# A change to a kernel

A Trainium2 kernel in Tile. Each change is traced through the code before it is run; then its result is given, and at the end why.

## The inputs

From the reference program:

~~~python
kernel_name = 'mk_sandwich_d1_jaxref_r4_06d1b7'
~~~

The reference program's inputs, by name, type and shape:

~~~text
L0_attn_x: float32 [8, 512, 256]
L0_attn_in_proj_w: float32 [1024, 256]
L0_attn_conv_w: float32 [512, 1, 4]
L0_attn_conv_b: float32 [512]
L0_attn_x_proj_w: float32 [33, 512]
L0_attn_dt_proj_w: float32 [512, 1]
L0_attn_dt_proj_b: float32 [512]
L0_attn_A_log: float32 [512, 16]
L0_attn_D: float32 [512]
L0_attn_out_proj_w: float32 [256, 512]
L0_ffn_Wq: float32 [16, 256, 64]
L0_ffn_Wk: float32 [16, 256, 64]
L0_ffn_Wv: float32 [16, 8, 256, 64]
L0_ffn_Wo: float32 [16, 8, 64, 256]
L0_ffn_Wsel_v: float32 [16, 8, 256]
L0_ffn_Wsel_o: float32 [16, 8, 256]
L0_ffn_ln1_g: float32 [256]
L0_ffn_ln1_b: float32 [256]
L0_ffn_ln2_g: float32 [256]
L0_ffn_ln2_b: float32 [256]
L0_ffn_W1: float32 [256, 1024]
L0_ffn_b1: float32 [1024]
L0_ffn_W2: float32 [1024, 256]
L0_ffn_b2: float32 [256]
~~~

## The kernel

This version passes the check below.

~~~python
import heapq
from contextlib import ExitStack
import concourse.bass as bass
import concourse.tile as tile
from concourse import mybir
from concourse._compat import with_exitstack
from concourse.masks import make_identity
F32 = mybir.dt.float32
AF = mybir.ActivationFunctionType
ALU = mybir.AluOpType
AX = mybir.AxisListType
PSUM = bass.MemoryType.PSUM
P = 128
B, S, D = 8, 512, 256
ND = D // P
NT = S // P
DI, NS, KC = 512, 16, 4
NC = DI // P
NG = 2
H, HP, E, F = 16, 64, 8, 1024
NF = F // P
NROT, BASE = 32, 10000.0
EPS = 1e-5
X0 = 6.5
S0 = 0.99849881774
FAR = 1e30
STEP = 9.6
MANUAL = {mybir.EngineType.PE, mybir.EngineType.DVE, mybir.EngineType.Activation, mybir.EngineType.Pool}
CW, CB, DTB, DD, AL = 0, 4, 5, 6, 7
NCH = AL + NS
class _Norm:
    def __init__(self, nc, const, pool):
        self.nc, self.pool = nc, pool
        self.power = const.tile([P, NT], F32, name="minus_half")
        nc.gpsimd.memset(self.power, -0.5)
    def __call__(self, out, rows):
        nc, n = self.nc, len(rows)
        st = self.pool.tile([P, n, 6], F32, tag="ln_st", name="ln_st")
        mv = self.pool.tile([P, n, 2], F32, tag="ln_mv", name="ln_mv")
        rs = self.pool.tile([P, n], F32, tag="ln_rs", name="ln_rs")
        for i, r in enumerate(rows):
            nc.vector.bn_stats(st[:, i, :], r)
            nc.vector.bn_aggr(mv[:, i, :], st[:, i, :])
            yield 0.7
        nc.vector.tensor_scalar(rs, mv[:, :, 1], EPS, None, ALU.add)
        nc.gpsimd.tensor_tensor(rs, rs, self.power[:, :n], ALU.pow)
        yield 2.2
        for i, r in enumerate(rows):
            nc.vector.tensor_scalar(
                out[:, i, :], r, mv[:, i, 0:1], rs[:, i : i + 1], ALU.subtract, ALU.mult
            )
            yield 0.7
class _Order:
    def __init__(self):
        self.now, self.n, self.queue = 0.0, 0, []
    def pe(self, us):
        self.now += us
    def after(self, us, do):
        heapq.heappush(self.queue, (self.now + us, self.n, do))
        self.n += 1
    def start(self, parts, us=0.0):
        def go():
            wait = next(parts, None)
            if wait is not None:
                self.after(wait, go)
        self.after(us, go)
    def run(self, until=None):
        while self.queue and (self.queue[0][0] <= self.now if until is None else not until()):
            at, _, do = heapq.heappop(self.queue)
            self.now = max(self.now, at)
            do()
@with_exitstack
def kernel_body(
    ctx: ExitStack,
    tc: tile.TileContext,
    x: bass.AP,
    m_in: bass.AP,
    m_chan: bass.AP,
    m_x: bass.AP,
    m_dt: bass.AP,
    m_out: bass.AP,
    wqk: bass.AP,
    wv: bass.AP,
    wo: bass.AP,
    wsel: bass.AP,
    w1: bass.AP,
    b1: bass.AP,
    w2: bass.AP,
    rows: bass.AP,
    rope: bass.AP,
    turn: bass.AP,
    out: bass.AP,
):
    nc = tc.nc
    const = ctx.enter_context(tc.tile_pool(name="const", bufs=1))
    small = ctx.enter_context(tc.tile_pool(name="small", bufs=4))
    ident = const.tile([P, P], F32, name="ident")
    make_identity(nc, ident)
    norm = _Norm(nc, const, small)
    args = (x, m_in, m_chan, m_x, m_dt, m_out, wqk, wv, wo, wsel, w1, b1, w2, rows, rope, turn)
    _layers(tc, ident, norm, *args, out)
def _layers(
    tc, ident, norm, x, m_in, m_chan, m_x, m_dt, m_out, wqk, wv, wo, wsel, w1, b1, w2, rows, rope,
    turn, out,
):
    nc = tc.nc
    with ExitStack() as ctx:
        pool = lambda name, bufs, **kw: ctx.enter_context(tc.tile_pool(name=name, bufs=bufs, **kw))
        const = pool("const1", 1)
        wpool = pool("weights", 2)
        seq = pool("seq", 2)
        big = pool("big", 6)
        half = pool("half", 5)
        work = pool("work", 2)
        one = pool("one", 1)
        step = pool("step", 2)
        small = pool("small1", 4)
        psum = pool("psum", 3, space=PSUM)
        psum_a = pool("psum_a", 1, space=PSUM)
        x1_d = [tc.dram_tile([P, NT, D], F32, name=f"x1_d_{b}") for b in range(B)]
        go_d = [tc.dram_tile([H * E, S], F32, name=f"go_d_{b}") for b in range(B)]
        bc_d = [tc.dram_tile([2 * NS + 1, S], F32, name=f"bc_d_{b}") for b in range(B)]
        wqk_d = [tc.dram_tile([P, 2, ND, P], F32, name=f"wqk_d_{i}") for i in range(H // 2)]
        chan = const.tile([P, NC, NCH], F32, name="chan")
        nc.sync.dma_start(out=chan, in_=m_chan)
        w_x = const.tile([P, NC, 2 * NS + 1], F32, name="w_x")
        nc.sync.dma_start(out=w_x, in_=m_x)
        w_dt = const.tile([P, NC], F32, name="w_dt")
        nc.sync.dma_start(out=w_dt, in_=m_dt.rearrange("o (m p) -> p (o m)", p=P))
        decay = const.tile([P, NC, NS], F32, name="decay")
        nc.scalar.activation(decay, chan[:, :, AL : AL + NS], AF.Exp)
        nc.vector.tensor_scalar(decay, decay, -1.0, None, ALU.mult)
        w_sel = const.tile([P, ND, 2 * H * E], F32, name="w_sel")
        nc.sync.dma_start(out=w_sel, in_=wsel)
        angle = const.tile([P, 2, 1, S], F32, name="angle")
        nc.sync.dma_start(out=angle[:, :, 0, :], in_=rope)
        half_turn = const.tile([P, P], F32, name="half_turn")
        nc.sync.dma_start(out=half_turn, in_=turn)
        b1_t = const.tile([P, NF], F32, name="b1_t")
        nc.sync.dma_start(out=b1_t, in_=b1)
        rows_t = const.tile([P, 5, D], F32, name="rows_t")
        nc.sync.dma_start(
            out=rows_t.rearrange("p r d -> p (r d)"), in_=rows.to_broadcast([P, 5 * D])
        )
        g1, o1, g2, o2, b2_t = (rows_t[:, i : i + 1, :].to_broadcast([P, NT, D]) for i in range(5))
        order = const.tile([P, E], F32, name="order")
        for e in range(E):
            nc.gpsimd.memset(order[:, e : e + 1], float(E - e))
        def scale_queries():
            for i in range(H // 2):
                w = wpool.tile([P, 2, ND, P], F32, tag="wqk", name=f"wqk_s_{i}")
                nc.sync.dma_start(out=w, in_=wqk[i])
                nc.vector.tensor_scalar(w[:, 0], w[:, 0], HP**-0.5, None, ALU.mult)
                nc.sync.dma_start(out=wqk_d[i], in_=w)
        def banks(name):
            return psum.tile([P, 2, S], F32, tag="mm", name=name)
        def to_features(to, frm, name):
            ps = banks(f"ps_tr_{name}")
            for c in range(ND):
                for t in range(NT):
                    nc.tensor.transpose(ps[:, c, bass.ts(t, P)], frm[:, t, bass.ts(c, P)], ident)
            nc.scalar.copy(to, ps)
        das = [const.tile([P, NG, S], F32, name=f"da_{i}") for i in range(2)]
        for da in das:
            nc.gpsimd.memset(da[:, :, 0:1], 0.0)
        n = NT * 2 * H
        state = {}
        order_of = _Order()
        pe, after = order_of.pe, order_of.after
        def mamba(b):
            xin = big.tile([P, NT, D], F32, tag="big", name=f"xin_{b}")
            nc.sync.dma_start(out=xin, in_=x[b].rearrange("(t p) d -> p t d", p=P))
            xn = big.tile([P, NT, D], F32, tag="big", name=f"xn_m_{b}")
            yield 0.1
            yield from norm(xn, [xin[:, t, :] for t in range(NT)])
            xt = one.tile([P, ND, S], F32, tag="xt_m", name=f"xt_m_{b}")
            to_features(xt, xn, f"m_{b}")
            pe(1.05)
            yield 1.5
            def project(m):
                w = wpool.tile([P, ND, 2 * P], F32, tag="w_m", name=f"w_in_{b}_{m}")
                nc.sync.dma_start(out=w, in_=m_in[:, :, m * P : (m + 2) * P])
                ps = banks(f"ps_in_{b}_{m}")
                for i in range(2):
                    for c in range(ND):
                        nc.tensor.matmul(
                            ps[:, i, :], lhsT=w[:, c, bass.ts(i, P)], rhs=xt[:, c, :],
                            start=(c == 0), stop=(c == ND - 1),
                        )
                pe(3.42)
                return ps
            xc = one.tile([P, NC, S], F32, tag="xc", name=f"xc_{b}")
            raw = []
            for m in range(0, NC, 2):
                ps = project(m)
                raw.append(big.tile([P, 2, S], F32, tag="big", name=f"raw_{b}_{m}"))
                nc.scalar.copy(raw[-1], ps)
                yield 1.5
            for m in range(NC):
                src, to = raw[m // 2][:, m % 2, :], xc[:, m, :]
                tap = lambda k: chan[:, m, CW + k : CW + k + 1]
                nc.vector.tensor_scalar(
                    to, src, tap(KC - 1), chan[:, m, CB : CB + 1], ALU.mult, ALU.add
                )
                for k in range(KC - 1):
                    yield 0.8
                    late = KC - 1 - k
                    nc.vector.scalar_tensor_tensor(
                        to[:, late:], src[:, : S - late], tap(k), to[:, late:], ALU.mult, ALU.add
                    )
                yield 0.8
            nc.scalar.activation(xc, xc, AF.Silu)
            yield 4.0
            px = banks(f"ps_x_{b}")
            for m in range(NC):
                nc.tensor.matmul(
                    px[: 2 * NS + 1, 0, :], lhsT=w_x[:, m, :], rhs=xc[:, m, :],
                    start=(m == 0), stop=(m == NC - 1),
                )
            pe(3.42)
            bcd = half.tile([2 * NS + 1, S], F32, tag="half", name=f"bcd_{b}")
            nc.scalar.copy(bcd, px[: 2 * NS + 1, 0, :])
            nc.sync.dma_start(out=bc_d[b], in_=bcd)
            row = half.tile([P, S], F32, tag="half", name=f"row_{b}")
            nc.sync.dma_start(
                out=row, in_=bc_d[b][2 * NS : 2 * NS + 1, :].to_broadcast([P, S])
            )
            yield 8.0
            dt = one.tile([P, NC, S], F32, tag="dt", name=f"dt_{b}")
            dtx = one.tile([P, NC, S], F32, tag="dtx", name=f"dtx_{b}")
            us, lns = [], []
            for m in range(0, NC, 2):
                u = big.tile([P, 2, S], F32, tag="big", name=f"u_{b}_{m}")
                for i in range(2):
                    v = dict(scale=w_dt[:, m + i : m + i + 1], bias=chan[:, m + i, DTB : DTB + 1])
                    nc.scalar.activation(u[:, i, :], row, AF.Abs, **v)
                    nc.scalar.activation(dt[:, m + i, :], row, AF.Relu, **v)
                    yield 1.4
                nc.scalar.activation(u, u, AF.Exp, scale=-1.0)
                us.append(u)
                yield 1.1
            for m in range(0, NC, 2):
                lns.append(big.tile([P, 2, S], F32, tag="big", name=f"ln_{b}_{m}"))
                nc.scalar.activation(lns[-1], us[m // 2], AF.Ln, bias=1.0)
            yield 2.5
            for m in range(0, NC, 2):
                two, u, ln = slice(m, m + 2), us[m // 2], lns[m // 2]
                w = big.tile([P, 2, S], F32, tag="big", name=f"w_{b}_{m}")
                nc.vector.tensor_scalar(w, u, 1.0, 1.0, ALU.add, ALU.subtract)
                yield 1.2
                nc.vector.tensor_tensor(u, u, w, ALU.subtract)
                yield 1.2
                nc.vector.tensor_tensor(ln, ln, u, ALU.add)
                yield 1.2
                nc.vector.tensor_tensor(dt[:, two], dt[:, two], ln, ALU.add)
                yield 1.2
                nc.vector.tensor_tensor(dtx[:, two], dt[:, two], xc[:, two], ALU.mult)
                yield 1.2
                for i in range(2):
                    nc.scalar.mul(xc[:, m + i, :], xc[:, m + i, :], chan[:, m + i, DD : DD + 1])
            def decays(k):
                g, m = k // NC * NG, k % NC
                for j in range(NG):
                    nc.scalar.activation(
                        das[k % 2][:, j, 1:S], dt[:, m, 1:S], AF.Exp,
                        scale=decay[:, m, g + j : g + j + 1],
                    )
            def add(k, h, j):
                nc.gpsimd.dma_start(out=xc[:, k % NC, :], in_=h[:, j, :], accum_op=ALU.add)
            scanning.add(b)
            steps = NS // NG * NC
            decays(0)
            hs = {}
            for k in range(steps):
                g, m = k // NC * NG, k % NC
                if m == 0:
                    bt = step.tile([P, NG, S], F32, tag="bt", name=f"bt_{b}_{g}")
                    ct = step.tile([P, NG, S], F32, tag="ct", name=f"ct_{b}_{g}")
                    for to, r in ((bt, g), (ct, NS + g)):
                        nc.sync.dma_start(
                            out=to.rearrange("p n s -> p (n s)"),
                            in_=bc_d[b][r : r + NG, :].rearrange("n s -> (n s)").unsqueeze(0)
                            .to_broadcast([P, NG * S]),
                        )
                h = hs[k] = step.tile([P, NG, S], F32, tag="h", bufs=4, name=f"h_{b}_{k}")
                nc.vector.tensor_tensor(
                    h, bt, dtx[:, m : m + 1, :].to_broadcast([P, NG, S]), ALU.mult
                )
                if k:
                    add(k - 1, hs[k - 1], 0)
                if k > 1:
                    add(k - 2, hs.pop(k - 2), 1)
                yield STEP * 0.3
                flat = h.rearrange("p n s -> p (n s)")
                nc.vector.tensor_tensor_scan(
                    flat, das[k % 2].rearrange("p n s -> p (n s)"), flat, 0.0, ALU.mult, ALU.add
                )
                if k + 1 < steps:
                    decays(k + 1)
                yield STEP * 0.4
                nc.vector.tensor_tensor(h, h, ct, ALU.mult)
                yield STEP * 0.3
            add(steps - 1, hs[steps - 1], 0)
            add(steps - 2, hs[steps - 2], 1)
            add(steps - 1, hs[steps - 1], 1)
            sz = []
            for m in range(0, NC, 2):
                ps = project(NC + m)
                sz.append(big.tile([P, 2, S], F32, tag="big", name=f"sz_{b}_{m}"))
                nc.scalar.activation(sz[-1], ps, AF.Silu)
                yield 1.5
            xin = big.tile([P, NT, D], F32, tag="big", name=f"xin_1_{b}")
            nc.sync.dma_start(out=xin, in_=x[b].rearrange("(t p) d -> p t d", p=P))
            yield 3.0
            for m in range(0, NC, 2):
                nc.vector.tensor_tensor(xc[:, m : m + 2], xc[:, m : m + 2], sz[m // 2], ALU.mult)
                yield 1.3
            w = []
            for m in range(0, NC, 2):
                w.append(wpool.tile([P, 2, D], F32, tag="w_m", name=f"w_out_{b}_{m}"))
                nc.sync.dma_start(out=w[-1], in_=m_out[:, m : m + 2, :])
            po = banks(f"ps_out_{b}").rearrange("p a (t d) -> p (a t) d", d=D)
            for t in range(NT):
                for m in range(NC):
                    nc.tensor.matmul(
                        po[:, t, :], lhsT=xc[:, m, bass.ts(t, P)], rhs=w[m // 2][:, m % 2, :],
                        start=(m == 0), stop=(m == NC - 1),
                    )
                pe(1.71)
                if t == 1:
                    yield 0.0
            x1 = big.tile([P, NT, D], F32, tag="big", name=f"x1_{b}")
            nc.scalar.copy(x1, po)
            yield 1.2
            yield from norm(x1, [x1[:, t, :] for t in range(NT)])
            nc.vector.tensor_tensor(x1, x1, xin, ALU.add)
            nc.sync.dma_start(out=x1_d[b], in_=x1)
            yield 1.3
            xn = big.tile([P, NT, D], F32, tag="big", name=f"xn_{b}")
            yield from norm(xn, [x1[:, t, :] for t in range(NT)])
            yield 0.5
            xt = seq.tile([P, ND, S], F32, tag="xt", name=f"xt_{b}")
            to_features(xt, xn, f"g_{b}")
            pe(1.05)
            yield 2.0
            key = big.tile([P, n, E], F32, tag="big", name=f"key_{b}")
            s = big.tile([P, n, E], F32, tag="big", name=f"s_{b}")
            ps = banks(f"ps_sel_{b}")
            for t in range(NT):
                for c in range(ND):
                    nc.tensor.matmul(
                        ps[:, t // 2, bass.ts(t % 2, 2 * H * E)], lhsT=xt[:, c, bass.ts(t, P)],
                        rhs=w_sel[:, c, :], start=(c == 0), stop=(c == ND - 1),
                    )
            pe(3.42)
            flat = ps.rearrange("p a (n e) -> p (a n) e", e=E)
            nc.vector.tensor_scalar(key, flat, X0, None, ALU.min)
            nc.scalar.activation(s, flat, AF.Exp, scale=-1.0)
            yield 1.5
            nc.vector.tensor_scalar(s, s, 1.0, None, ALU.add)
            yield 1.2
            gv = seq.tile([P, NT, H, E], F32, tag="gv", name=f"gv_{b}")
            gt = half.tile([P, NT, H, E], F32, tag="half", name=f"gt_{b}")
            which = "p (t g h) e -> p t g h e"
            for g, to in ((0, gv), (1, gt)):
                mine = lambda tile: tile.rearrange(which, t=NT, g=2)[:, :, g]
                sg, kg = mine(s), mine(key)
                nc.vector.reciprocal(sg, sg)
                yield 3.3
                a = half.tile([P, NT, H, E], F32, tag="half", name=f"a_{b}_{g}")
                nc.vector.tensor_scalar(a, sg, S0, 0.0, ALU.subtract, ALU.max)
                yield 0.7
                nc.vector.scalar_tensor_tensor(kg, a, 16.0, kg, ALU.mult, ALU.add)
                yield 0.7
                for k in range(2):
                    hit = half.tile([P, NT, H, E], F32, tag="half", name=f"hit_{b}_{g}_{k}")
                    top = small.tile([P, NT, H], F32, tag="top", bufs=1, name=f"top_{b}_{g}_{k}")
                    wide = top.unsqueeze(3).to_broadcast([P, NT, H, E])
                    nc.vector.tensor_reduce(top, kg, AX.X, ALU.max)
                    yield 0.7
                    nc.vector.tensor_tensor(hit, kg, wide, ALU.is_equal)
                    yield 0.7
                    nc.vector.tensor_tensor(
                        hit, hit, order.unsqueeze(1).unsqueeze(1).to_broadcast([P, NT, H, E]),
                        ALU.mult,
                    )
                    yield 0.7
                    nc.vector.tensor_reduce(top, hit, AX.X, ALU.max)
                    yield 0.7
                    nc.vector.tensor_tensor(hit, hit, wide, ALU.is_equal)
                    yield 0.7
                    if k == 0:
                        nc.vector.scalar_tensor_tensor(kg, hit, -FAR, kg, ALU.mult, ALU.add)
                        yield 0.7
                        nc.vector.tensor_tensor(to, sg, hit, ALU.mult)
                    else:
                        nc.vector.tensor_tensor(hit, sg, hit, ALU.mult)
                        yield 0.7
                        nc.vector.tensor_tensor(to, to, hit, ALU.add)
                    yield 0.7
                if g == 0:
                    state[b] = xt, gv
            yield 1.0
            ps = banks(f"ps_go_{b}")
            for t in range(NT):
                nc.tensor.transpose(
                    ps[:, 0, bass.ts(t, P)], gt[:, t].rearrange("p h e -> p (h e)"), ident
                )
            pe(0.6)
            go = half.tile([P, S], F32, tag="half", name=f"go_{b}")
            nc.scalar.copy(go, ps[:, 0, :])
            nc.sync.dma_start(out=go_d[b], in_=go)
            gated.add(b)
        class Pair:
            def __init__(self, b, pair):
                self.b, self.pair, self.id = b, pair, f"{b}_{pair}"
                self.xt, self.gv = state[b]
                self.p, self.og = {}, {}
            def project(self):
                w = wpool.tile([P, 2, ND, P], F32, tag="wqk", name=f"wqk_{self.id}")
                nc.sync.dma_start(out=w, in_=wqk_d[self.pair])
                ps = banks(f"ps_qk_{self.id}")
                for i in range(2):
                    for c in range(ND):
                        nc.tensor.matmul(
                            ps[:, i, :], lhsT=w[:, i, c, :], rhs=self.xt[:, c, :],
                            start=(c == 0), stop=(c == ND - 1),
                        )
                pe(3.42)
                self.sin = work.tile([P, 2, S], F32, tag="p", name=f"sin_{self.id}")
                nc.vector.tensor_tensor(
                    self.sin, ps, angle[:, 1].to_broadcast([P, 2, S]), ALU.mult
                )
                self.qk = one.tile([P, 2, S], F32, tag="qk", name=f"qk_{self.id}")
                nc.vector.tensor_tensor(
                    self.qk, ps, angle[:, 0].to_broadcast([P, 2, S]), ALU.mult
                )
            def rotate(self):
                pr = banks(f"ps_turn_{self.id}")
                for i in range(2):
                    nc.tensor.matmul(
                        pr[:, i, :], lhsT=half_turn, rhs=self.sin[:, i, :], start=True, stop=True
                    )
                pe(1.71)
                nc.vector.tensor_tensor(self.qk, self.qk, pr, ALU.add)
            def scores(self, t):
                if t == 0:
                    self.pt = one.tile([P, 2, NT, S], F32, tag="pt", name=f"pt_{self.id}")
                ps = banks(f"ps_s_{self.id}_{t}")
                for j in range(2):
                    feats = slice(j * HP, j * HP + HP)
                    nc.tensor.matmul(
                        ps[:, j, :], lhsT=self.qk[feats, 0, bass.ts(t, P)], rhs=self.qk[feats, 1, :],
                        start=True, stop=True,
                    )
                pe(1.13)
                low = small.tile([P, 2], F32, tag="low", name=f"low_{self.id}_{t}")
                nc.vector.tensor_reduce(low, ps, AX.X, ALU.max, negate=True)
                p = self.p[t] = work.tile([P, 2, S], F32, tag="p", name=f"p_{self.id}_{t}")
                total = small.tile([P, 2], F32, tag="total", name=f"total_{self.id}_{t}")
                def exponentials():
                    for j in range(2):
                        nc.scalar.activation(
                            p[:, j, :], ps[:, j, :], AF.Exp, bias=low[:, j : j + 1],
                            accum_out=total[:, j : j + 1],
                        )
                def scaled():
                    nc.vector.reciprocal(total, total)
                    for j in range(2):
                        nc.scalar.mul(p[:, j, :], p[:, j, :], total[:, j : j + 1])
                after(1.3, exponentials)
                after(3.4, scaled)
            def turn_over(self, t):
                pp = banks(f"ps_pt_{self.id}_{t}")
                for j in range(2):
                    for i in range(NT):
                        nc.tensor.transpose(
                            pp[:, j, bass.ts(i, P)], self.p[t][:, j, bass.ts(i, P)], ident
                        )
                pe(1.05)
                nc.scalar.copy(
                    self.pt[:, :, :, bass.ts(t, P)], pp.rearrange("p j (i q) -> p j i q", q=P)
                )
            def values(self, k):
                if k == 0:
                    self.v = one.tile([P, 2, NT, HP], F32, tag="v", name=f"v_{self.id}")
                j, t = k // 2, k % 2 * 2
                if t == 0:
                    self.wv = wpool.tile([P, ND, E * HP], F32, tag="wv", name=f"wv_{self.id}_{j}")
                    nc.sync.dma_start(out=self.wv, in_=wv[2 * self.pair + j])
                ps = banks(f"ps_v_{self.id}_{k}")
                for i in range(2):
                    for c in range(ND):
                        nc.tensor.matmul(
                            ps[:, i, :], lhsT=self.xt[:, c, bass.ts(t + i, P)],
                            rhs=self.wv[:, c, :], start=(c == 0), stop=(c == ND - 1),
                        )
                pe(3.42)
                ve = work.tile([P, 2, E, HP], F32, tag="ve", name=f"ve_{self.id}_{k}")
                gate = self.gv[:, t : t + 2, 2 * self.pair + j, :]
                nc.vector.tensor_tensor(
                    ve, ps.rearrange("p a (e i) -> p a e i", i=HP),
                    gate.unsqueeze(3).to_broadcast([P, 2, E, HP]), ALU.mult,
                )
                nc.gpsimd.tensor_tensor(ve[:, :, 0:4], ve[:, :, 0:4], ve[:, :, 4:8], ALU.add)
                nc.gpsimd.tensor_tensor(ve[:, :, 0:2], ve[:, :, 0:2], ve[:, :, 2:4], ALU.add)
                nc.gpsimd.tensor_tensor(
                    self.v[:, j, t : t + 2, :], ve[:, :, 0], ve[:, :, 1], ALU.add
                )
            def attend(self):
                po = banks(f"ps_o_{self.id}")
                for t in range(NT):
                    for j in range(2):
                        nc.tensor.matmul(
                            po[j * HP : j * HP + HP, 0, :], lhsT=self.v[:, j, t, :],
                            rhs=self.pt[:, j, t, :], start=(t == 0), stop=(t == NT - 1),
                        )
                pe(4.4)
                self.o = one.tile([P, 1, S], F32, tag="o", name=f"o_{self.id}")
                nc.scalar.copy(self.o, po[:, 0:1, :])
                after(0.8, lambda: self.weigh(0))
                after(2.0, lambda: self.weigh(1))
            def weigh(self, q):
                gb = wpool.tile([P, 2, S], F32, tag="gb", name=f"gb_{self.id}_{q}")
                for j in range(2):
                    r = (2 * self.pair + j) * E + 2 * q
                    nc.sync.dma_start(
                        out=gb[j * HP : j * HP + HP].rearrange("p e s -> p (e s)"),
                        in_=go_d[self.b][r : r + 2, :].rearrange("e s -> (e s)")
                        .unsqueeze(0).to_broadcast([HP, 2 * S]),
                    )
                og = self.og[q] = work.tile([P, 2, S], F32, tag="og", name=f"og_{self.id}_{q}")
                nc.vector.tensor_tensor(og, self.o.to_broadcast([P, 2, S]), gb, ALU.mult)
            def add_output(self, k):
                if self.pair == 0 and k == 0:
                    sums[self.b] = psum_a.tile([P, ND, S], F32, tag="sum", name=f"ps_a_{self.b}")
                pa, q, i = sums[self.b], k // 2, k % 2
                if i == 0:
                    w = self.wo = wpool.tile(
                        [P, 2, D], F32, tag="wo", bufs=3, name=f"wo_{self.id}_{q}"
                    )
                    for j in range(2):
                        nc.sync.dma_start(
                            out=w[j * HP : j * HP + HP],
                            in_=wo[2 * self.pair + j][:, q, :].rearrange("(i p) d -> p i d", i=2),
                        )
                for c in range(ND):
                    nc.tensor.matmul(
                        pa[:, c, :], lhsT=self.wo[:, i, bass.ts(c, P)], rhs=self.og[q][:, i, :],
                        start=(self.pair == 0 and k == 0),
                        stop=(self.pair == H // 2 - 1 and k == E - 1),
                    )
                pe(1.71)
                if i == 1 and q + 2 < E // 2:
                    self.weigh(q + 2)
        def feed_forward(b, pa):
            xt, _ = state.pop(b)
            acc = big.tile([P, ND, S], F32, tag="big", name=f"acc_{b}")
            nc.vector.tensor_tensor(acc, xt, pa, ALU.add)
            yield 2.0
            while b + 2 < B and b + 2 not in scanning:
                yield 2.0
            ps = banks(f"ps_acc_{b}")
            ps = ps.rearrange("p a (t d) -> p (a t) d", d=D)
            for t in range(NT):
                for c in range(ND):
                    nc.tensor.transpose(ps[:, t, bass.ts(c, P)], acc[:, c, bass.ts(t, P)], ident)
            pe(1.05)
            y = big.tile([P, NT, D], F32, tag="big", name=f"y_{b}")
            nc.scalar.copy(y, ps)
            yield 2.0
            slow = 2.0
            for wait in norm(y, [y[:, t, :] for t in range(NT)]):
                yield wait * slow
            nc.vector.tensor_tensor(y, y, g1, ALU.mult)
            yield 1.3 * slow
            nc.vector.tensor_tensor(y, y, o1, ALU.add)
            yield 1.3 * slow
            yt = big.tile([P, ND, S], F32, tag="big", name=f"yt_{b}")
            to_features(yt, y, f"f_{b}")
            pe(1.05)
            yield 2.0
            nc.vector.tensor_tensor(y, y, b2_t, ALU.add)
            for k in range(2):
                w = big.tile([P, ND, F // 2], F32, tag="big", name=f"w1_{b}_{k}")
                nc.sync.dma_start(out=w, in_=w1[:, :, k * F // 2 : (k + 1) * F // 2])
                hid = []
                for f in range(0, NF // 2, 2):
                    ps = banks(f"ps_f1_{b}_{k}_{f}")
                    h = big.tile([P, 2, S], F32, tag="big", name=f"hid_{b}_{k}_{f}")
                    for i in range(2):
                        at = k * NF // 2 + f + i
                        for c in range(ND):
                            nc.tensor.matmul(
                                ps[:, i, :], lhsT=w[:, c, bass.ts(f + i, P)], rhs=yt[:, c, :],
                                start=(c == 0), stop=(c == ND - 1),
                            )
                        pe(1.71)
                        nc.scalar.activation(
                            h[:, i, :], ps[:, i, :], AF.Relu, bias=b1_t[:, at : at + 1]
                        )
                    hid.append(h)
                    yield 6.0
                w = big.tile([P, NF // 2, D], F32, tag="big", name=f"w2_{b}_{k}")
                nc.sync.dma_start(out=w, in_=w2[:, k * NF // 2 : (k + 1) * NF // 2, :])
                ps = banks(f"ps_f2_{b}_{k}").rearrange("p a (t d) -> p (a t) d", d=D)
                for t in range(NT):
                    for f in range(NF // 2):
                        nc.tensor.matmul(
                            ps[:, t, :], lhsT=hid[f // 2][:, f % 2, bass.ts(t, P)], rhs=w[:, f, :],
                            start=(f == 0), stop=(f == NF // 2 - 1),
                        )
                    pe(1.71)
                    if t == 1:
                        yield 0.0
                nc.vector.tensor_tensor(y, y, ps, ALU.add)
                yield 6.0
            z = big.tile([P, NT, D], F32, tag="big", name=f"z_{b}")
            x1 = big.tile([P, NT, D], F32, tag="big", name=f"x1_f_{b}")
            nc.sync.dma_start(out=x1, in_=x1_d[b])
            for wait in norm(z, [y[:, t, :] for t in range(NT)]):
                yield wait * slow
            nc.vector.tensor_tensor(z, z, g2, ALU.mult)
            yield 1.3 * slow
            nc.vector.tensor_tensor(z, z, o2, ALU.add)
            yield 1.3 * slow
            for wait in norm(z, [z[:, t, :] for t in range(NT)]):
                yield wait * slow
            nc.vector.tensor_tensor(z, z, x1, ALU.add)
            nc.sync.dma_start(out=out[b].rearrange("(t p) d -> p t d", p=P), in_=z)
        sums, gated, scanning = {}, set(), set()
        def ahead(n):
            for part in (
                n.project, "v0", n.rotate, 0, 1, "s0", "v1", "s1", 2, 3, "t0", "s2", "v2", "t1",
                "s3", 4, 5, "v3", "t2", 6, "t3", 7,
            ):
                if isinstance(part, int):
                    if last:
                        last.add_output(part)
                elif isinstance(part, str):
                    {"v": n.values, "s": n.scores, "t": n.turn_over}[part[0]](int(part[1]))
                else:
                    part()
                order_of.run()
        last = None
        with tc.manual_schedule(engines=MANUAL):
            order_of.start(mamba(0))
            order_of.run(lambda: 0 in gated)
            scale_queries()
            for b in range(B):
                if b + 1 < B:
                    order_of.start(mamba(b + 1))
                for pair in range(H // 2):
                    now = Pair(b, pair)
                    ahead(now)
                    if pair == 0 and b:
                        order_of.start(feed_forward(b - 1, sums[b - 1]))
                    now.attend()
                    order_of.run()
                    last = now
                if b + 1 < B:
                    order_of.run(lambda: b + 1 in state)
            order_of.run(lambda: 1 in last.og)
            for k in range(E):
                last.add_output(k)
                order_of.run()
            order_of.start(feed_forward(B - 1, sums[B - 1]))
            order_of.run(lambda: not order_of.queue)
def _constants(np):
    half = NROT // 2
    inv = np.float32(BASE) ** (-np.arange(half, dtype=np.float32) / np.float32(half))
    ang = inv[:, None] * np.arange(S, dtype=np.float32)[None, :]
    cos, sin = np.ones((HP, S), np.float32), np.zeros((HP, S), np.float32)
    cos[:NROT] = np.tile(np.cos(ang), (2, 1))
    sin[:NROT] = np.tile(np.sin(ang), (2, 1))
    rope = np.stack([np.tile(cos, (2, 1)), np.tile(sin, (2, 1))], 1)
    turn = np.zeros((P, P), np.float32)
    for h in range(2):
        for i in range(half):
            a, b = h * HP + i, h * HP + half + i
            turn[b, a] = -1.0
            turn[a, b] = 1.0
    return rope, turn
def _laid_out(np, v):
    v = {k: np.asarray(a) for k, a in v.items()}
    m = {k[len("L0_attn_"):]: a for k, a in v.items() if k.startswith("L0_attn_")}
    f = {k[len("L0_ffn_"):]: a for k, a in v.items() if k.startswith("L0_ffn_")}
    def blocks(a):
        return np.moveaxis(a.reshape(-1, P, *a.shape[1:]), 0, 1)
    chan = np.concatenate(
        [m["conv_w"][:, 0, :]] + [m[k][:, None] for k in ("conv_b", "dt_proj_b", "D")] + [m["A_log"]], 1
    )
    x_rows = np.concatenate([m["x_proj_w"][1:], m["x_proj_w"][:1]], 0)
    qk = np.stack([f["Wq"], f["Wk"]], 0).reshape(2, H // 2, 2, ND, P, HP)
    qk = qk.transpose(1, 4, 0, 3, 2, 5).reshape(H // 2, P, 2, ND, P)
    wv = f["Wv"].reshape(H, E, ND, P, HP).transpose(0, 3, 2, 1, 4).reshape(H, P, ND, E * HP)
    wo = f["Wo"].reshape(H, E // 2, P, D).transpose(0, 2, 1, 3)
    sel = np.stack([f["Wsel_v"], f["Wsel_o"]], 0).reshape(2 * H * E, D)
    rope, turn = _constants(np)
    return {
        "x": m["x"],
        "m_in": blocks(m["in_proj_w"].T),
        "m_chan": blocks(chan),
        "m_x": blocks(x_rows.T),
        "m_dt": m["dt_proj_w"].reshape(1, DI),
        "m_out": blocks(m["out_proj_w"].T),
        "wqk": qk,
        "wv": wv,
        "wo": wo,
        "wsel": blocks(sel.T),
        "w1": blocks(f["W1"]),
        "b1": blocks(f["b1"]),
        "w2": blocks(f["W2"]),
        "rows": np.concatenate([f[k] for k in ("ln1_g", "ln1_b", "ln2_g", "ln2_b", "b2")])[None],
        "rope": rope,
        "turn": turn,
    }
def kernel(**inputs):
    import numpy as np
    import concourse.bacc as bacc
    from concourse.bass_utils import run_bass_kernel_spmd
    nc = bacc.Bacc("TRN2", target_bir_lowering=False, num_devices=1)
    arrays, args = {}, []
    for name, a in _laid_out(np, inputs).items():
        a = np.ascontiguousarray(a)
        arrays[f"in_{name}_dram"] = a
        dt = mybir.dt.from_np(a.dtype)
        args.append(nc.dram_tensor(f"in_{name}_dram", a.shape, dt, kind="ExternalInput").ap())
    args.append(nc.dram_tensor("out_dram", (B, S, D), F32, kind="ExternalOutput").ap())
    with tile.TileContext(nc) as tc:
        kernel_body(tc, *args)
    r = run_bass_kernel_spmd(nc, [arrays], core_ids=[0])
    return r.results[0]["out_dram"]
~~~

## The check

Each version is built for the chip and then run in the instruction-level simulator with its race detector on. The run must end, and the outputs must be finite and agree with the reference within bounds. A version can fail by a data race, a semaphore race, a deadlock, NaN or inf, wrong values, a read of memory that it has not written, or a refusal by the build. The simulator fills memory that was never written with NaN and refuses most reads of bytes that still belong to an earlier tile. Tile gives a tile its slot at its first write; tiles of one tag take their slots in the order in which the code first writes them, while other ready work may be reordered; a deadlock over slots is found when the kernel is built. The race detector takes semaphore waits and drains, with what follows from them, as order. Queue order serves between TensorE's matmuls and transposes, except in the row-tile case below; on another engine it does not order a compute instruction's write after an earlier compute instruction's read, whatever the distance. It also counts as data races, when nothing orders them, two engines on one PSUM bank and 32-partition quadrant, reads included; two matmuls from different row tiles of one tiling mode into one bank and quadrant; and two Pool instructions in which different Q7 cores both read or both write the same 16 partitions, the cores being counted from each operand's start partition. A wait on an engine's compute instruction covers its earlier compute instructions. Most reads of SBUF or PSUM bytes last written under another tensor's name are refused, padding included.

## Change 1, to the kernel above

~~~diff
--- before.py
+++ after.py
@@ -24,7 +24,7 @@
 X0 = 6.5
 S0 = 0.99849881774
 FAR = 1e30
-STEP = 9.6
+STEP, ALONE = 10.2, 4.8
 MANUAL = {mybir.EngineType.PE, mybir.EngineType.DVE, mybir.EngineType.Activation, mybir.EngineType.Pool}
 CW, CB, DTB, DD, AL = 0, 4, 5, 6, 7
 NCH = AL + NS
@@ -93,7 +93,7 @@
 ):
     nc = tc.nc
     const = ctx.enter_context(tc.tile_pool(name="const", bufs=1))
-    small = ctx.enter_context(tc.tile_pool(name="small", bufs=4))
+    small = ctx.enter_context(tc.tile_pool(name="small", bufs=3))
     ident = const.tile([P, P], F32, name="ident")
     make_identity(nc, ident)
     norm = _Norm(nc, const, small)
@@ -109,7 +109,7 @@
         const = pool("const1", 1)
         wpool = pool("weights", 2)
         seq = pool("seq", 2)
-        big = pool("big", 6)
+        big = pool("big", 7)
         half = pool("half", 5)
         work = pool("work", 2)
         one = pool("one", 1)
@@ -138,11 +138,11 @@
         nc.sync.dma_start(out=half_turn, in_=turn)
         b1_t = const.tile([P, NF], F32, name="b1_t")
         nc.sync.dma_start(out=b1_t, in_=b1)
-        rows_t = const.tile([P, 5, D], F32, name="rows_t")
+        rows_t = const.tile([P, 4, D], F32, name="rows_t")
         nc.sync.dma_start(
-            out=rows_t.rearrange("p r d -> p (r d)"), in_=rows.to_broadcast([P, 5 * D])
+            out=rows_t.rearrange("p r d -> p (r d)"), in_=rows[:, : 4 * D].to_broadcast([P, 4 * D])
         )
-        g1, o1, g2, o2, b2_t = (rows_t[:, i : i + 1, :].to_broadcast([P, NT, D]) for i in range(5))
+        g1, o1, g2, o2 = (rows_t[:, i : i + 1, :].to_broadcast([P, NT, D]) for i in range(4))
         order = const.tile([P, E], F32, name="order")
         for e in range(E):
             nc.gpsimd.memset(order[:, e : e + 1], float(E - e))
@@ -171,6 +171,7 @@
             xin = big.tile([P, NT, D], F32, tag="big", name=f"xin_{b}")
             nc.sync.dma_start(out=xin, in_=x[b].rearrange("(t p) d -> p t d", p=P))
             xn = big.tile([P, NT, D], F32, tag="big", name=f"xn_m_{b}")
+            step_us = STEP if b else ALONE
             yield 0.1
             yield from norm(xn, [xin[:, t, :] for t in range(NT)])
             xt = one.tile([P, ND, S], F32, tag="xt_m", name=f"xt_m_{b}")
@@ -245,11 +246,12 @@
             yield 2.5
             for m in range(0, NC, 2):
                 two, u, ln = slice(m, m + 2), us[m // 2], lns[m // 2]
-                w = big.tile([P, 2, S], F32, tag="big", name=f"w_{b}_{m}")
-                nc.vector.tensor_scalar(w, u, 1.0, 1.0, ALU.add, ALU.subtract)
-                yield 1.2
-                nc.vector.tensor_tensor(u, u, w, ALU.subtract)
-                yield 1.2
+                for i in range(2):
+                    w = half.tile([P, S], F32, tag="half", name=f"w_{b}_{m + i}")
+                    nc.vector.tensor_scalar(w, u[:, i, :], 1.0, 1.0, ALU.add, ALU.subtract)
+                    yield 0.6
+                    nc.vector.tensor_tensor(u[:, i, :], u[:, i, :], w, ALU.subtract)
+                    yield 0.7
                 nc.vector.tensor_tensor(ln, ln, u, ALU.add)
                 yield 1.2
                 nc.vector.tensor_tensor(dt[:, two], dt[:, two], ln, ALU.add)
@@ -290,19 +292,21 @@
                     add(k - 1, hs[k - 1], 0)
                 if k > 1:
                     add(k - 2, hs.pop(k - 2), 1)
-                yield STEP * 0.3
+                yield step_us * 0.3
                 flat = h.rearrange("p n s -> p (n s)")
                 nc.vector.tensor_tensor_scan(
                     flat, das[k % 2].rearrange("p n s -> p (n s)"), flat, 0.0, ALU.mult, ALU.add
                 )
                 if k + 1 < steps:
                     decays(k + 1)
-                yield STEP * 0.4
+                yield step_us * 0.4
                 nc.vector.tensor_tensor(h, h, ct, ALU.mult)
-                yield STEP * 0.3
+                yield step_us * 0.3
             add(steps - 1, hs[steps - 1], 0)
             add(steps - 2, hs[steps - 2], 1)
             add(steps - 1, hs[steps - 1], 1)
+            while b >= 2 and b - 2 not in finished:
+                yield 2.0
             sz = []
             for m in range(0, NC, 2):
                 ps = project(NC + m)
@@ -329,6 +333,8 @@
                 pe(1.71)
                 if t == 1:
                     yield 0.0
+            if b + 1 < B:
+                order_of.start(mamba(b + 1), 1.0)
             x1 = big.tile([P, NT, D], F32, tag="big", name=f"x1_{b}")
             nc.scalar.copy(x1, po)
             yield 1.2
@@ -537,7 +543,7 @@
                 pa, q, i = sums[self.b], k // 2, k % 2
                 if i == 0:
                     w = self.wo = wpool.tile(
-                        [P, 2, D], F32, tag="wo", bufs=3, name=f"wo_{self.id}_{q}"
+                        [P, 2, D], F32, tag="wo", name=f"wo_{self.id}_{q}"
                     )
                     for j in range(2):
                         nc.sync.dma_start(
@@ -580,7 +586,9 @@
             to_features(yt, y, f"f_{b}")
             pe(1.05)
             yield 2.0
-            nc.vector.tensor_tensor(y, y, b2_t, ALU.add)
+            b2 = half.tile([P, 1, D], F32, tag="half", name=f"b2_{b}")
+            nc.sync.dma_start(out=b2[:, 0, :], in_=rows[:, 4 * D :].to_broadcast([P, D]))
+            nc.vector.tensor_tensor(y, y, b2.to_broadcast([P, NT, D]), ALU.add)
             for k in range(2):
                 w = big.tile([P, ND, F // 2], F32, tag="big", name=f"w1_{b}_{k}")
                 nc.sync.dma_start(out=w, in_=w1[:, :, k * F // 2 : (k + 1) * F // 2])
@@ -628,7 +636,8 @@
                 yield wait * slow
             nc.vector.tensor_tensor(z, z, x1, ALU.add)
             nc.sync.dma_start(out=out[b].rearrange("(t p) d -> p t d", p=P), in_=z)
-        sums, gated, scanning = {}, set(), set()
+            finished.add(b)
+        sums, gated, scanning, finished = {}, set(), set(), set()
         def ahead(n):
             for part in (
                 n.project, "v0", n.rotate, 0, 1, "s0", "v1", "s1", 2, 3, "t0", "s2", "v2", "t1",
@@ -645,11 +654,9 @@
         last = None
         with tc.manual_schedule(engines=MANUAL):
             order_of.start(mamba(0))
-            order_of.run(lambda: 0 in gated)
+            order_of.run(lambda: 0 in state)
             scale_queries()
             for b in range(B):
-                if b + 1 < B:
-                    order_of.start(mamba(b + 1))
                 for pair in range(H // 2):
                     now = Pair(b, pair)
                     ahead(now)
~~~

### Trace

1. The diff, in order.
 - `STEP` becomes 10.2 and `ALONE` 4.8 is new. They are pacing numbers in the issue order only.
 - The `small` pool goes from 4 to 3 buffers (`ln_st`, `ln_mv`, `ln_rs`), and `big` from 6 to 7.
 - `rows_t` shrinks to four rows. `b2` is loaded per batch into tag `half`.
 - `w_{b}_{m}` moves from `big` to two `[P, S]` halves in `half`.
 - The scan uses `step_us`. Before the `sz` projection a loop waits for `b - 2 in finished`.
 - `mamba(b + 1)` is started inside `mamba(b)` after the output projection, no longer at the head of the batch loop.
 - `wo` loses `bufs=3` and takes 2. `finished` is added.
 - The first wait becomes `0 in state` instead of `0 in gated`.

2. Space, bytes per partition.
 - Constants: 20768.
 - `weights`: 24576 for `wqk`, `w_m`, `wv`, `gb`, plus 4096 for `wo`.
 - `seq` 12288, `big` 7 × 4096 = 28672, `half` 10240, `work` 24576.
 - `one`: 4096 + 3 × 8192 + 4096 + 16384 + 2048 + 2048 = 53248.
 - `step`: 16384 + 16384 = 32768. Small tags: about 992.
 - The sum is 212224. The Trainium skill's SBUF page gives about 208 KiB usable, so it fits with about 600 bytes over.

3. `b2`. Does the DMA fill what is read? `rows[:, 4 * D :]` has 256 columns, written to `b2[:, 0, :]`, the whole tile, and the Vector add broadcasts over NT. Four rows remain for `g1, o1, g2, o2`. This closes.

4. The split `w`. Each half computes `(u+1)-1` into its own tile and subtracts it from the same `u[:, i, :]`. Shapes are `[P, 512]` on both sides and `ln + u` follows both. In `half`, the live tiles then are at most `gt`, one of `hit`, `a` or `go`, `row` or `bcd`, `w`, and `b2`, which is five slots. This closes.

5. `big`. Can a tile wait for one released only later in issue order? At the overlap, `mamba(b)` holds at most `key` and `s`, `mamba(b+1)` at most two `u` and two `ln`, and `feed_forward(b-1)` at most `acc` until `b + 1 in scanning` is met: at most 2 + 4 + 1 = 7. The `finished` loop holds back `sz` until the earlier feed-forward ends. No cycle shows.

6. The start of batch 0. `order_of.run(lambda: 0 in state)` ends right after the resume that sets `state[0]`. That is the end of the g = 0 trip; the same resume issues the g = 1 reciprocal and yields 3.3. What remains before `go_d[0]` is written? Counting resumes: `a` is 1 and `kg` 2. For k = 0, five top-and-hit operations are 3 to 7, the FAR step 8, and `to` 9. For k = 1, 10 to 14, then `hit` 15 and `to` 16. Resume 17 leaves the loop and yields 1.0. Resume 18 does the transposes, `nc.sync.dma_start(out=go_d[b], in_=go)` and `gated.add(b)`. So 18 resumes are owed.

7. How many happen before the first reader? `go()` pushes the next resume at `self.now + wait`, and `run()` pops only what is at or before `now`. A callback that charges no PE time therefore advances `mamba(0)` once per `run()`.
 - In `ahead(Pair(0,0))`, `last` is None, so the eight integer parts add no `pe` and resume nothing.
 - The fourteen other parts each add at least 1.05, above 0.7. The first adds 3.42, above 3.3. They give resumes 1 to 14.
 - `attend()` adds 4.4, schedules `weigh(0)` at +0.8 and `weigh(1)` at +2.0, and the following `run()` gives resume 15, whose successor is due at +0.7.
 - Pair 1 starts with `project`, 3.42. Its `run()` pops resume 16 at +0.7, then `weigh(0)` at +0.8, then `weigh(1)` at +2.0. Resume 17 is pushed at the new now + 0.7.

8. Could `mamba(1)` advance `now` inside a `run()` and speed this up? Its PE charges are `to_features`, two projections, `px`, and then nothing until after the scan. Counting from its start, `px` falls near 42 µs, while `state[0]` is set near 52 µs. After `px` it yields 8.0 and runs Abs, Relu, Exp, Ln, and 32 scan steps of 10.2. So no charge from it lands in this window, and the count stands.

9. What does `weigh(0)` read? For pair 0 it is `go_d[self.b][r : r + 2, :]` with r = 0 and 8, for j = 0 and 1, on batch 0. The only writer of `go_d[0]` is resume 18, which is emitted two resumes after these reads. Tile draws dependencies from accesses already traced, so the loads cannot wait on a write not yet traced. The write would instead follow as a later access. `go_d[0]` is a distinct `dram_tile` with no other write.

10. Do later batches have the same gap? From b = 1, `last` is set, so the eight `add_output` parts add 1.71 each. That makes 22 resumes in `ahead` alone, above 18. Those batches already started on `b + 1 in state`, which shows why the gate on batch 0 mattered.

11. Remaining places. `wo` with two buffers: `add_output` finishes both k of one q before the next tile, so two suffice. `small` with three: a slot returns when its norm's last reader ends, and the norms of `mamba` and `feed_forward` use at most two at once. No certain fault there.

12. Weighed: the reads of `go_d[0]` before its write follow from the fixed issue order and occur on every run. Space and the slots close. The forecast is a read of memory never written, met when batch 0's first gate rows are loaded.

Verdict before the run: it reads memory that it has not written, or goes out of bounds (chance of passing: 6 in 100).

### Result

The version produced NaN or inf.

~~~text
NonfiniteError: go_d_0_111 has 65536 nan elements, 100%
~~~

## Trying a fix

Step 9 found this fault: `go_d_0_111` is `go_d[0]`. The gate `0 in state` set it off. The repair must hold `attend()` until `b in gated`, which still lets projections and scores start early.

~~~diff
--- before.py
+++ after.py
@@ -663,4 +663,5 @@
                     if pair == 0 and b:
                         order_of.start(feed_forward(b - 1, sums[b - 1]))
+                    order_of.run(lambda: b in gated)
                     now.attend()
                     order_of.run()
~~~

After `ahead(Pair(0, 0))`, four of the 18 resumes remain; the new wait issues them, so the write of `go_d[0]` precedes both `weigh` calls. Later batches have 22 resumes in `ahead`, so the wait should return at once. No bytes are added. `mamba(1)` moves a few pacing units earlier: `big` then holds at most `key`, `s`, two `u` and two `ln`, below seven. The remaining risk is a second fault that the NaN hid. Chance of passing: 82 in 100.

The patched version passed the check.

The run confirms that the wait before `now.attend()` removes the NaN and uncovers no second fault in the simulator; the patched version was not run on a chip. It cures the fault: the `go_d[b]` store is now issued before each `weigh`. The early projections and scores stay. Batch 0 gives up issuing `attend()` ahead of its last gate work. Restoring the first wait to `0 in gated` would also mend it, but batch 0's first projections and scores would then be issued only after the gate work.

## Why change 1 failed

Tile draws a dependency only on accesses already traced, so a tile's write, in DRAM too, must come in issue order before the reads that need it. In the passing kernel the first wait on `gated` gave batch 0 that order.

A chip would be harmed (not run): the load has no producer traced, so nothing makes it wait, and it takes whatever DRAM held. The Trainium skill's DMA page leaves only a completion wait to order such DMAs.

The trace in hindsight. The forecast was right in the failure and its mechanism; the verdict named a read of unwritten memory, and the run reported it as NaN or inf, the fill of that memory. Steps 6 and 7 decided it, and both hold when recounted; step 8 holds in that `mamba(1)` charges no PE time between `px` and the end of its scan. The patched version's pass settles, for the simulator and its own issue order, the doubts over `big`, `half`, `wo` and `small`, since the patch leaves their buffers untouched.

To carry over. When an issue-order gate is moved to an earlier event, count the steps still owed before each write that the gate covered and compare with the first read in issue order, starting with the first trip, where optional work may add no time.
